# A change to a kernel

A Trainium2 kernel in Tile for eight cores. Each change is traced through the code before it is run; then its result is given, and at the end why.

## The inputs

From the reference program:

~~~python
kernel_name = 'mk_xattn_seq_d2_seqx_r2_84c247'
~~~

The reference program's inputs, by name, type and shape, before any split over the cores:

~~~text
x: bfloat16 [8, 224, 512]
ctx_1024: bfloat16 [8, 750, 512]
L0_xattn_W_qkv: bfloat16 [1536, 512]
L0_xattn_b_qkv: bfloat16 [1536]
L0_xattn_W_o: bfloat16 [512, 512]
L0_xattn_b_o: bfloat16 [512]
L0_xattn_ln_gamma: bfloat16 [512]
L0_xattn_ln_beta: bfloat16 [512]
L1_xattn_Wq: bfloat16 [512, 512]
L1_xattn_bq: bfloat16 [512]
L1_xattn_Wk: bfloat16 [512, 512]
L1_xattn_bk: bfloat16 [512]
L1_xattn_Wv: bfloat16 [512, 512]
L1_xattn_bv: bfloat16 [512]
L1_xattn_Wo: bfloat16 [512, 512]
L1_xattn_bo: bfloat16 [512]
L1_xattn_gamma: bfloat16 [512]
L1_xattn_beta: bfloat16 [512]
~~~

## The kernel

This version passes the check below.

~~~python
import concourse.tile as tile
import concourse.bass as bass
from concourse import mybir
from concourse.libnrt import PhysicalAddress
from concourse.masks import make_identity
from concourse.replica_groups import get_dma_mask_from_physical, logical_to_physical_core_id
def input_shard_spec():
    a = ("core_a", "core_b", "hbm")
    return {"x": (a, None, None), "ctx_1024": (a, None, None)}
KVN = [128, 128, 128, 128, 128, 110]
HALVES = [(0, 128), (128, 96)]
GROUPS = [(0, 1, 4, 5), (2, 3, 6, 7), (8, 9, 12, 13), (10, 11, 14, 15)]
SCALE = 1.0 / (32.0 ** 0.5)
def kernel(tc, ins, outs):
    nc = tc.nc
    bf = mybir.dt.bfloat16
    f32 = mybir.dt.float32
    AF = mybir.ActivationFunctionType
    ALU = mybir.AluOpType
    out = outs[0]
    import contextlib
    with contextlib.ExitStack() as es:
        sb = es.enter_context(tc.tile_pool(name="sbp", bufs=1))
        wk = es.enter_context(tc.tile_pool(name="wkp", bufs=2))
        ps_s = es.enter_context(tc.tile_pool(name="ps_s", bufs=2, space=bass.MemoryType.PSUM))
        ps_a = es.enter_context(tc.tile_pool(name="ps_a", bufs=1, space=bass.MemoryType.PSUM))
        ps_c = es.enter_context(tc.tile_pool(name="ps_c", bufs=1, space=bass.MemoryType.PSUM))
        ps_m = es.enter_context(tc.tile_pool(name="ps_m", bufs=2, space=bass.MemoryType.PSUM))
        ident = sb.tile([128, 128], bf, name="ident")
        make_identity(nc, ident[:])
        mhalf = sb.tile([128, 1], f32, name="mhalf")
        nc.gpsimd.memset(mhalf[:], -0.5)
        ctx_n = sb.tile([128, 6, 512], bf, name="ctx_n")
        x_n = sb.tile([128, 2, 512], bf, name="x_n")
        cx = ins["ctx_1024"]
        qkv = ins["L0_xattn_W_qkv"]
        c5 = cx[0, 0:640, :].rearrange("(k p) d -> p k d", p=128)
        wkn = sb.tile([128, 2, 512], bf, name="wkn")
        wqn = sb.tile([128, 2, 512], bf, name="wqn")
        wk_src = qkv[512:1024, :].rearrange("(t p) i -> p t i", p=128)
        wq_src = qkv[0:512, :].rearrange("(t p) i -> p t i", p=128)
        nc.sync.dma_start(out=wkn[:, 0, :], in_=wk_src[:, 0, :])
        nc.sync.dma_start(out=ctx_n[:, 0:2, :], in_=c5[:, 0:2, :])
        nc.sync.dma_start(out=ctx_n[:, 2:4, :], in_=c5[:, 2:4, :])
        nc.sync.dma_start(out=wqn[:, 0, :], in_=wq_src[:, 0, :])
        nc.sync.dma_start(out=x_n[:, 0, :], in_=ins["x"][0, 0:128, :])
        nc.sync.dma_start(out=ctx_n[:, 4, :], in_=c5[:, 4, :])
        nc.sync.dma_start(out=ctx_n[:110, 5, :], in_=cx[0, 640:750, :])
        nc.sync.dma_start(out=wkn[:, 1, :], in_=wk_src[:, 1, :])
        nc.sync.dma_start(out=x_n[:96, 1, :], in_=ins["x"][0, 128:224, :])
        nc.sync.dma_start(out=wqn[:, 1, :], in_=wq_src[:, 1, :])
        biasA_n = sb.tile([12, 128], bf, name="biasA_n")
        biasB_n = sb.tile([20, 128], bf, name="biasB_n")
        def row(ap):
            return ap.rearrange("(t p) -> t p", p=128)
        nc.gpsimd.dma_start(out=biasA_n[:], in_=row(ins["L0_xattn_b_qkv"][:]))
        for i, nm in enumerate(["L1_xattn_bq", "L1_xattn_bk", "L0_xattn_ln_gamma", "L0_xattn_ln_beta", "L1_xattn_bv"]):
            nc.gpsimd.dma_start(out=biasB_n[4 * i:4 * i + 4, :], in_=row(ins[nm][:]))
        BQ = [0, 12]
        BK = [4, 16]
        G0, B0 = 20, 24
        BV = [8, 28]
        WT = {}
        def loadw(nm, ap):
            t = sb.tile([128, 4, 512], bf, name="wt_" + nm)
            nc.sync.dma_start_transpose(out=t[:], in_=ap)
            WT[nm] = t
        WT["k0"] = sb.tile([128, 4, 512], bf, name="wt_k0")
        WT["q0"] = sb.tile([128, 4, 512], bf, name="wt_q0")
        def bcast(nm, ap, eng=None):
            t = sb.tile([128, 512], bf, name=nm)
            (eng or nc.sync).dma_start(out=t[:], in_=ap.partition_broadcast(128))
            return t
        loadw("v0", qkv[1024:1536, :])
        nc.sync.dma_start_transpose(out=WT["k0"][:, :, 256:512], in_=qkv[768:1024, :])
        nc.sync.dma_start_transpose(out=WT["q0"][:, :, 256:512], in_=qkv[256:512, :])
        loadw("k1", ins["L1_xattn_Wk"][:, :])
        loadw("o0", ins["L0_xattn_W_o"][:, :])
        bob = [bcast("bob0", ins["L0_xattn_b_o"][:])]
        loadw("q1", ins["L1_xattn_Wq"][:, :])
        loadw("v1", ins["L1_xattn_Wv"][:, :])
        bob.append(bcast("bob1", ins["L1_xattn_bo"][:]))
        gb0 = bcast("gb0", ins["L0_xattn_ln_gamma"][:])
        bb0 = bcast("bb0", ins["L0_xattn_ln_beta"][:])
        loadw("o1", ins["L1_xattn_Wo"][:, :])
        gb1 = bcast("gb1", ins["L1_xattn_gamma"][:])
        bb1 = bcast("bb1", ins["L1_xattn_beta"][:])
        P = []
        for i in range(24):
            t = sb.tile([128, 2, 4, 128], bf, name=f"P{i}")
            if i >= 12:
                nc.gpsimd.memset(t[:, :, :, 96:128], 0.0)
            P.append(t)
        pcount = [0]
        ctxT = sb.tile([128, 4, 768], bf, name="ctxT")
        xT = sb.tile([128, 4, 224], bf, name="xT")
        x1T = sb.tile([128, 4, 224], bf, name="x1T")
        biasT = sb.tile([128, 32], f32, name="biasT")
        KT = [sb.tile([128, 4, 768], bf, name=f"KT{l}") for l in range(2)]
        QT = [sb.tile([128, 4, 224], bf, name=f"QT{l}") for l in range(2)]
        V = [sb.tile([128, 6, 16, 33], bf, name=f"V{l}") for l in range(2)]
        for l in range(2):
            nc.gpsimd.memset(KT[l][:, :, 750:768], 0.0)
            nc.gpsimd.memset(V[l][:, :, :, 32:33], 1.0)
        def T(dst_ps, src, n):
            nc.tensor.transpose(dst_ps, src, ident[:n, :n])
        TAGS = {"m": ps_m, "s": ps_s, "c": ps_c, "av": ps_a}
        def pro_ps(tag):
            return TAGS[tag].tile([128, 4, 128], bf, name="ptr", tag=tag)
        def evac(dst, src, eng):
            if eng == 0:
                nc.vector.tensor_copy(dst, src)
            else:
                nc.scalar.copy(dst, src)
        def tr_ctx(k, eng, tag):
            n = KVN[k]
            pt = pro_ps(tag)
            for j in range(4):
                T(pt[:, j, :n], ctx_n[:n, k, j * 128:(j + 1) * 128], n)
            evac(ctxT[:, :, k * 128:k * 128 + n], pt[:, :, :n], eng)
        def tr_x(hf, eng, tag):
            q0, qn = HALVES[hf]
            pt = pro_ps(tag)
            for j in range(4):
                T(pt[:, j, :qn], x_n[:qn, hf, j * 128:(j + 1) * 128], qn)
            evac(xT[:, :, q0:q0 + qn], pt[:, :, :qn], eng)
        def tr_w(nm, src, t, eng, tag):
            pt = pro_ps(tag)
            for j in range(4):
                T(pt[:, j, :], src[:, t, j * 128:(j + 1) * 128], 128)
            evac(WT[nm][:, :, t * 128:(t + 1) * 128], pt[:], eng)
        def tr_bias(src, n, off, tag="c"):
            pt = TAGS[tag].tile([128, 20], bf, name="ptb", tag=tag)
            T(pt[:, :n], src[:, :], n)
            nc.vector.tensor_copy(biasT[:, off:off + n], pt[:, :n])
        KC = [(0, 512), (512, 238)]
        KC = [(0, 512), (512, 238), (0, 256), (256, 256)]
        def kproj(l, t, c, act=False):
            c0, cn = KC[c]
            pk = ps_m.tile([128, 512], f32, name="pk", tag="m")
            for j in range(4):
                nc.tensor.matmul(pk[:, :cn], WT[f"k{l}"][:, j, t * 128:(t + 1) * 128],
                                 ctxT[:, j, c0:c0 + cn], start=(j == 0), stop=(j == 3))
            bias = biasT[:, BK[l] + t:BK[l] + t + 1]
            if act:
                nc.scalar.activation(KT[l][:, t, c0:c0 + cn], pk[:, :cn], AF.Identity, bias=bias)
            else:
                nc.vector.tensor_scalar(KT[l][:, t, c0:c0 + cn], pk[:, :cn], bias, None, op0=ALU.add)
        def vproj(l, k, act=False):
            n = KVN[k]
            pv = ps_m.tile([128, 16, 32], f32, name="pv", tag="m")
            for j in range(4):
                nc.tensor.matmul(pv[:n], ctxT[:, j, k * 128:k * 128 + n], WT[f"v{l}"][:, j, :],
                                 start=(j == 0), stop=(j == 3))
            if act:
                nc.scalar.copy(V[l][:n, k, :, 0:32], pv[:n])
            else:
                nc.vector.tensor_copy(V[l][:n, k, :, 0:32], pv[:n])
        def qproj0(t, q0=0, q1=224, tag="c"):
            pq = TAGS[tag].tile([128, 224], f32, name="pq", tag=tag)
            for j in range(4):
                nc.tensor.matmul(pq[:, :q1 - q0], WT["q0"][:, j, t * 128:(t + 1) * 128], xT[:, j, q0:q1],
                                 start=(j == 0), stop=(j == 3))
            nc.vector.tensor_scalar(QT[0][:, t, q0:q1], pq[:, :q1 - q0], biasT[:, BQ[0] + t:BQ[0] + t + 1], None, op0=ALU.add)
        def qproj1(hf):
            q0, qn = HALVES[hf]
            pq = ps_c.tile([128, 4, 128], f32, name="pq1", tag="c")
            for t in range(4):
                for j in range(4):
                    nc.tensor.matmul(pq[:, t, :qn], WT["q1"][:, j, t * 128:(t + 1) * 128],
                                     x1T[:, j, q0:q0 + qn], start=(j == 0), stop=(j == 3))
            nc.vector.tensor_tensor(QT[1][:, :, q0:q0 + qn], pq[:, :, :qn],
                                    biasT[:, BQ[1]:BQ[1] + 4].unsqueeze(2).to_broadcast([128, 4, qn]), op=ALU.add)
        dens = sb.tile([128, 2, 2, 2, 8], f32, name="dens")
        res = {}
        pows = {}
        xr = {}
        ctxT_o = {(l, hf): sb.tile([128, 4, 128], bf, name=f"co{l}{hf}") for l in range(2) for hf in range(2)}
        STEPS = [(l, hf, sg, kind) for l in range(2) for hf in range(2) for sg in range(2) for kind in (0, 2, 1)]
        loc = {}
        def scores(i, parts):
            l, hf, sg, kind = STEPS[i]
            q0, qn = HALVES[hf]
            ss = {p: ps_s.tile([128, 2, 4, 128], f32, name=f"s{p}", tag="s") for p in parts}
            pp = {p: P[(2 * i + p) % len(P)] for p in parts}
            if kind < 2:
                seq = [(2 * sg + kind, k, k) for k in range(4)]
            else:
                seq = [(2 * sg + r, 4 + e, 2 * r + e) for r in range(2) for e in range(2)]
            for t, k, slot in seq:
                for g in range(4):
                    p = g // 2
                    if p not in parts:
                        continue
                    nc.tensor.matmul(ss[p][:, g % 2, slot, :qn], KT[l][32 * g:32 * g + 32, t, k * 128:(k + 1) * 128],
                                     QT[l][32 * g:32 * g + 32, t, q0:q0 + qn], start=True, stop=True,
                                     tile_position=(32 * g, 0))
                    loc[l, hf, 4 * t + g, k] = (pp[p], g % 2, slot)
            for p in parts:
                nc.scalar.activation(pp[p][:, :, :, :qn], ss[p][:, :, :, :qn], AF.Exp, scale=SCALE)
        avt = {}
        KORD = [[0, 1, 2, 3, 4, 5], [4, 5, 0, 1, 2, 3]]
        def av_part(l, hf, t, first, last, tag="av"):
            if first:
                avt[l, hf] = TAGS[tag].tile([128, 8, 33], f32, name="av", tag=tag)
            av = avt[l, hf]
            for h in range(4 * t, 4 * t + 4):
                for i, k in enumerate(KORD[t % 2]):
                    p, b, slot = loc[l, hf, h, k]
                    n = KVN[k]
                    nc.tensor.matmul(av[:, h % 8, :], p[:n, b, slot, :], V[l][:n, k, h, :], start=(i == 0), stop=(i == 5))
            if last:
                q0, qn = HALVES[hf]
                a = 0 if not first or t % 2 == 0 else 4
                z = 4 * (t % 2) + 4
                d = dens[:qn, l, hf, t // 2, a:z]
                nc.vector.reciprocal(d, av[:qn, a:z, 32])
                cn = wk.tile([128, 8, 32], bf, name="cn", tag="cn")
                nc.vector.tensor_tensor(cn[:qn, a:z], av[:qn, a:z, 0:32], d.unsqueeze(2).to_broadcast([qn, z - a, 32]), op=ALU.mult)
                cnt[l, hf, t] = (cn, [(2 * (t // 2) + x, x) for x in range(a // 4, z // 4)])
        cnt = {}
        def tc_part(l, hf, t):
            q0, qn = HALVES[hf]
            cn, js = cnt[l, hf, t]
            pool, tag = (ps_m, "m") if l == 1 and hf == 1 else (ps_c, "c")
            pt = pool.tile([128, 2, 128], bf, name="ptc", tag=tag)
            cf = cn[:].rearrange("p h d -> p (h d)")
            for i, (j, x) in enumerate(js):
                T(pt[:, i, :qn], cf[:qn, x * 128:(x + 1) * 128], qn)
            j0, jn = js[0][0], len(js)
            nc.vector.tensor_tensor(ctxT_o[l, hf][:, j0:j0 + jn, :qn], pt[:, :jn, :qn],
                                    biasT[:, BV[l] + j0:BV[l] + j0 + jn].unsqueeze(2).to_broadcast([128, jn, qn]), op=ALU.add)
        pot = {}
        def po_part(l, hf, js):
            q0, qn = HALVES[hf]
            if (l, hf) not in pot:
                pot[l, hf] = ps_c.tile([128, 512], f32, name="po", tag="c")
                if (l, hf) == (1, 1):
                    for i, part in enumerate(xr[1, 1]):
                        nc.tensor.matmul(pot[l, hf][:qn], ident[:qn, :qn], part[:qn], start=(i == 0), stop=False)
            po = pot[l, hf]
            for j in js:
                nc.tensor.matmul(po[:qn], ctxT_o[l, hf][:, j, :qn], WT[f"o{l}"][:, j, :],
                                 start=(j == 0 and (l, hf) != (1, 1)), stop=(j == 3))
            if not js:
                return
            if js[-1] == 3:
                ln_part(l, hf)
        lnx = {}
        def ln_part(l, hf):
            q0, qn = HALVES[hf]
            po = pot[l, hf]
            if (l, hf) == (1, 1):
                y = po
            else:
                y = wk.tile([128, 512], f32, name="y", tag="y")
                nc.vector.tensor_tensor(y[:qn], po[:qn], xr[l, hf][:qn], op=ALU.add)
            st = wk.tile([128, 6], f32, name="st", tag="st")
            nc.vector.bn_stats(st[:qn], y[:qn])
            mv = wk.tile([128, 2], f32, name="mv", tag="mv")
            nc.vector.bn_aggr(mv[:qn], st[:qn])
            ve = wk.tile([128, 1], f32, name="ve", tag="ve")
            nc.vector.tensor_scalar_add(ve[:qn], mv[:qn, 1:2], 1e-5)
            rs = wk.tile([128, 1], f32, name="rs", tag="rs")
            pows[l, hf] = nc.gpsimd.tensor_tensor(rs[:qn], ve[:qn], mhalf[:qn], op=ALU.pow)
            if l == 0:
                xh = wk.tile([128, 512], bf, name="xh", tag="xh")
                nc.vector.tensor_scalar(xh[:qn], y[:qn], mv[:qn, 0:1], rs[:qn], op0=ALU.subtract, op1=ALU.mult)
                lnx[hf] = xh
            else:
                yo = sb.tile([128, 512], bf, name=f"yo{hf}")
                tt = wk.tile([128, 512], f32, name="tt", tag="tt")
                if hf == 0:
                    nc.gpsimd.tensor_scalar(tt[:qn], y[:qn], mv[:qn, 0:1], rs[:qn], op0=ALU.subtract, op1=ALU.mult)
                    nc.gpsimd.tensor_tensor(tt[:qn], tt[:qn], gb1[:qn], op=ALU.mult)
                    nc.gpsimd.tensor_tensor(yo[:qn], tt[:qn], bb1[:qn], op=ALU.add)
                    res[hf] = yo
                    return
                for c in (slice(0, 256), slice(256, 512)):
                    nc.vector.scalar_tensor_tensor(tt[:qn, c], y[:qn, c], mv[:qn, 0:1], gb1[:qn, c], op0=ALU.subtract, op1=ALU.mult)
                for c in (slice(0, 256), slice(256, 512)):
                    nc.vector.scalar_tensor_tensor(yo[:qn, c], tt[:qn, c], rs[:qn], bb1[:qn, c], op0=ALU.mult, op1=ALU.add)
                res[hf] = yo
        def tx_part(hf, tag="av"):
            q0, qn = HALVES[hf]
            xh = lnx[hf]
            pt = TAGS[tag].tile([128, 4, 128], bf, name="ptx", tag=tag)
            for j in range(4):
                T(pt[:, j, :qn], xh[:qn, j * 128:(j + 1) * 128], qn)
            for j in range(4):
                nc.vector.tensor_scalar(x1T[:, j, q0:q0 + qn], pt[:, j, :qn], biasT[:, G0 + j:G0 + j + 1],
                                        biasT[:, B0 + j:B0 + j + 1], op0=ALU.mult, op1=ALU.add)
            t = sb.tile([128, 512], f32, name=f"xr1_{hf}")
            nc.gpsimd.tensor_tensor(t[:qn], xh[:qn], gb0[:qn], op=ALU.mult)
            nc.gpsimd.tensor_tensor(t[:qn], t[:qn], bb0b[:qn], op=ALU.add)
            xr[1, hf] = t
            if hf == 1:
                hi = sb.tile([128, 512], bf, name="xhi")
                lo = sb.tile([128, 512], bf, name="xlo")
                nc.gpsimd.tensor_copy(hi[:qn], t[:qn])
                nc.gpsimd.tensor_tensor(lo[:qn], t[:qn], hi[:qn], op=ALU.subtract)
                xr[1, hf] = (hi, lo)
        warm = sb.tile([128, 128], bf, name="warm")
        nc.vector.memset(warm[:], 0.5)
        wps = ps_a.tile([128, 128], f32, name="wps", tag="av")
        for hf, (q0, qn) in enumerate(HALVES):
            t = sb.tile([128, 512], f32, name=f"xr0_{hf}")
            nc.gpsimd.tensor_tensor(t[:qn], x_n[:qn, hf, :], bob[0][:qn], op=ALU.add)
            xr[0, hf] = t
        bb0b = sb.tile([128, 512], f32, name="bb0b")
        nc.gpsimd.tensor_tensor(bb0b[:], bb0[:], bob[1][:], op=ALU.add)
        S = lambda i: scores(i, (0, 1))
        S0 = lambda i: scores(i, (0,))
        S1 = lambda i: scores(i, (1,))
        AV = lambda l, hf, t: av_part(l, hf, t, t % 2 == 0, t % 2 == 1)
        K, VV, Q, TC, PO, TX, Q1 = kproj, vproj, qproj0, tc_part, po_part, tx_part, qproj1
        ALL = [0, 1, 2, 3]
        with tc.manual_schedule(engines={mybir.EngineType.PE}):
            def W(n, tag="m"):
                for _ in range(n):
                    wt = TAGS[tag].tile([128, 512], f32, name="wt", tag=tag)
                    nc.tensor.matmul(wt[:], ident[:], ctxT[:, 0, 0:512], start=True, stop=True)
            def H():
                wt = ps_m.tile([128, 512], f32, name="wt", tag="m")
                nc.tensor.matmul(wt[:, :256], ident[:], ctxT[:, 0, 0:256], start=True, stop=True)
            for _ in range(18):
                nc.tensor.matmul(wps[:], warm[:], warm[:], start=True, stop=True)
            tr_w("k0", wkn, 0, 0, "m")
            tr_ctx(0, 1, "s")
            tr_ctx(1, 0, "s")
            tr_bias(biasA_n, 12, 0, "m")
            tr_ctx(2, 1, "c")
            tr_ctx(3, 0, "av")
            K(0, 0, 2)
            tr_w("q0", wqn, 0, 1, "m")
            tr_x(0, 0, "s")
            K(0, 0, 3, True)
            Q(0, 0, 128, "c")
            tr_ctx(4, 1, "av")
            tr_ctx(5, 0, "m")
            S(0)
            tr_w("k0", wkn, 1, 0, "av")
            K(0, 0, 1); tr_x(1, 0, "c"); K(0, 1, 1); tr_w("q0", wqn, 1, 0, "av"); Q(0, 128, 224, "c"); VV(0, 0, True); Q(1); K(0, 1, 0)
            S(1)
            tr_bias(biasB_n, 20, 12); VV(0, 1, True); K(0, 2, 0)
            S(2)
            Q(2); VV(0, 2, True); K(0, 2, 1)
            S(3)
            K(0, 3, 1); Q(3); VV(0, 3, True)
            S(4)
            K(0, 3, 0); VV(0, 4, True)
            S(5)
            VV(0, 5, True); K(1, 0, 0)
            S(6)
            AV(0, 0, 0); AV(0, 0, 1); K(1, 0, 1)
            S(7)
            AV(0, 0, 2); TC(0, 0, 1); AV(0, 0, 3); K(1, 1, 0, True); TC(0, 0, 3)
            S(8)
            K(1, 1, 1, True); PO(0, 0, ALL)
            S(9)
            AV(0, 1, 0); K(1, 2, 0, True); AV(0, 1, 1); K(1, 2, 1, True)
            S(10)
            VV(1, 0); TX(0); K(1, 3, 0, True)
            S(11)
            TC(0, 1, 1); Q1(0); AV(0, 1, 2)
            S(12)
            AV(0, 1, 3); VV(1, 1)
            S(13)
            TC(0, 1, 3); VV(1, 2); PO(0, 1, ALL)
            S(14)
            VV(1, 3, True); K(1, 3, 1, True)
            S(15)
            VV(1, 4, True); VV(1, 5, True); TX(1, "m")
            S(16)
            AV(1, 0, 0); Q1(1)
            S(17)
            AV(1, 0, 1); av_part(1, 0, 2, True, False, "m")
            S0(18); H(); S1(18); av_part(1, 0, 3, False, True)
            S0(19); TC(1, 0, 1); H(); S1(19); H(); TC(1, 0, 3)
            S0(20); H(); S1(20); PO(1, 0, ALL)
            S0(21); AV(1, 1, 0); S1(21); H()
            S0(22); AV(1, 1, 1); S1(22); H(); H()
            S0(23); TC(1, 1, 1); av_part(1, 1, 2, True, True, "m"); S1(23); PO(1, 1, []); PO(1, 1, [0, 1])
            av_part(1, 1, 3, True, True)
            TC(1, 1, 2); W(2, "s")
            TC(1, 1, 3); PO(1, 1, [2]); W(1, "s")
            PO(1, 1, [3])
        ev = [sb.tile([128, 7, 512], bf, name=f"ev{hf}") for hf in range(2)]
        EV = [ev[0][:], ev[1][:96]]
        with tc.collective(replica_groups=[list(range(8))], shared_outs=EV, sems=2) as cc:
            for sig in cc.barrier_signals:
                tc.add_manual_dep(sig, pows[1, 0].ins.name, mybir.DependencyInfo(mybir.DependencyClass.NoSync, mybir.DependencyReason.DATA), reason="late")
            for hf, (q0, qn) in enumerate(HALVES):
                recv = cc.sems[hf]
                for arm in tc.SwitchCoreId([mybir.EngineType.Pool, mybir.EngineType.SP], n=128):
                    rank = arm.logical % 8
                    base = arm.logical - rank
                    root = logical_to_physical_core_id(base, arm.node_id_4)
                    if rank:
                        pa = PhysicalAddress.from_phys(root, node_id=arm.node_id_4)
                        mask = get_dma_mask_from_physical(arm.pa.phys, root)
                        cc.remote_dma(ev[hf][:qn, rank - 1, :], res[hf][:qn], remote_sem=recv,
                                      pid=pa.pnc, routing_id=pa.rid, dma_engine_mask=mask)
                    else:
                        inc = sum(bin(get_dma_mask_from_physical(
                            logical_to_physical_core_id(base + r, arm.node_id_4), root)).count("1") for r in range(1, 8))
                        if hf == 0:
                            cc.wait_entry_barrier(synchronizes=EV)
                        cc.wait_inc(recv, inc, acquire=[EV[hf]])
                        nc.sync.dma_start(out=out[0, q0:q0 + qn, :], in_=res[hf][:qn])
                        nc.sync.dma_start(out=out[1:8, q0:q0 + qn, :].rearrange("b p f -> p b f"), in_=ev[hf][:qn])
~~~

## The check

Each version is built for the chip and then run in the instruction-level simulator with its race detector on. The run must end, and the outputs must be finite and agree with the reference within bounds. A version can fail by a data race, a semaphore race, a deadlock, NaN or inf, wrong values, a read of memory that it has not written, or a refusal by the build. The simulator fills memory that was never written with NaN and refuses most reads of bytes that still belong to an earlier tile. Tile gives a tile its slot at its first write; tiles of one tag take their slots in the order in which the code first writes them, while other ready work may be reordered; a deadlock over slots is found when the kernel is built.

## Change 1, to the kernel above

~~~diff
--- before.py
+++ after.py
@@ -105,6 +105,7 @@
         def T(dst_ps, src, n):
             nc.tensor.transpose(dst_ps, src, ident[:n, :n])
         TAGS = {"m": ps_m, "s": ps_s, "c": ps_c, "av": ps_a}
+        ct = ["c"]
         def pro_ps(tag):
             return TAGS[tag].tile([128, 4, 128], bf, name="ptr", tag=tag)
         def evac(dst, src, eng):
@@ -164,7 +165,7 @@
             nc.vector.tensor_scalar(QT[0][:, t, q0:q1], pq[:, :q1 - q0], biasT[:, BQ[0] + t:BQ[0] + t + 1], None, op0=ALU.add)
         def qproj1(hf):
             q0, qn = HALVES[hf]
-            pq = ps_c.tile([128, 4, 128], f32, name="pq1", tag="c")
+            pq = TAGS[ct[0]].tile([128, 4, 128], f32, name="pq1", tag=ct[0])
             for t in range(4):
                 for j in range(4):
                     nc.tensor.matmul(pq[:, t, :qn], WT["q1"][:, j, t * 128:(t + 1) * 128],
@@ -172,6 +173,12 @@
             nc.vector.tensor_tensor(QT[1][:, :, q0:q0 + qn], pq[:, :, :qn],
                                     biasT[:, BQ[1]:BQ[1] + 4].unsqueeze(2).to_broadcast([128, 4, qn]), op=ALU.add)
         dens = sb.tile([128, 2, 2, 2, 8], f32, name="dens")
+        nc.gpsimd.memset(dens[:], 1.0)
+        ones = sb.tile([128, 1], f32, name="ones")
+        nc.gpsimd.memset(ones[:], 1.0)
+        xr1 = [sb.tile([128, 512], f32, name=f"xr1_{hf}") for hf in range(2)]
+        xhl = [sb.tile([128, 512], bf, name=n) for n in ("xhi", "xlo")]
+        yo_t = [sb.tile([128, 512], bf, name=f"yo{hf}") for hf in range(2)]
         res = {}
         pows = {}
         xr = {}
@@ -210,20 +217,20 @@
                     n = KVN[k]
                     nc.tensor.matmul(av[:, h % 8, :], p[:n, b, slot, :], V[l][:n, k, h, :], start=(i == 0), stop=(i == 5))
             if last:
-                q0, qn = HALVES[hf]
-                a = 0 if not first or t % 2 == 0 else 4
-                z = 4 * (t % 2) + 4
-                d = dens[:qn, l, hf, t // 2, a:z]
-                nc.vector.reciprocal(d, av[:qn, a:z, 32])
-                cn = wk.tile([128, 8, 32], bf, name="cn", tag="cn")
-                nc.vector.tensor_tensor(cn[:qn, a:z], av[:qn, a:z, 0:32], d.unsqueeze(2).to_broadcast([qn, z - a, 32]), op=ALU.mult)
-                cnt[l, hf, t] = (cn, [(2 * (t // 2) + x, x) for x in range(a // 4, z // 4)])
+                normalise(l, hf, t, av, 0 if not first or t % 2 == 0 else 4, 4 * (t % 2) + 4)
+        def normalise(l, hf, t, av, a, z):
+            q0, qn = HALVES[hf]
+            d = dens[:qn, l, hf, t // 2, a:z]
+            nc.vector.reciprocal(d, av[:qn, a:z, 32])
+            cn = wk.tile([128, 8, 32], bf, name="cn", tag="cn")
+            nc.vector.tensor_tensor(cn[:qn, a:z], av[:qn, a:z, 0:32], d.unsqueeze(2).to_broadcast([qn, z - a, 32]), op=ALU.mult)
+            cnt[l, hf, t] = (cn, [(2 * (t // 2) + x, x) for x in range(a // 4, z // 4)])
         cnt = {}
         def tc_part(l, hf, t):
             q0, qn = HALVES[hf]
             cn, js = cnt[l, hf, t]
-            pool, tag = (ps_m, "m") if l == 1 and hf == 1 else (ps_c, "c")
-            pt = pool.tile([128, 2, 128], bf, name="ptc", tag=tag)
+            tag = "m" if l == 1 and hf == 1 else ct[0]
+            pt = TAGS[tag].tile([128, 2, 128], bf, name="ptc", tag=tag)
             cf = cn[:].rearrange("p h d -> p (h d)")
             for i, (j, x) in enumerate(js):
                 T(pt[:, i, :qn], cf[:qn, x * 128:(x + 1) * 128], qn)
@@ -233,19 +240,22 @@
         pot = {}
         def po_part(l, hf, js):
             q0, qn = HALVES[hf]
-            if (l, hf) not in pot:
-                pot[l, hf] = ps_c.tile([128, 512], f32, name="po", tag="c")
-                if (l, hf) == (1, 1):
-                    for i, part in enumerate(xr[1, 1]):
-                        nc.tensor.matmul(pot[l, hf][:qn], ident[:qn, :qn], part[:qn], start=(i == 0), stop=False)
+            if not js or js[0] == 0:
+                if (l, hf) != (1, 1) or not js:
+                    pot[l, hf] = TAGS[ct[0]].tile([128, 512], f32, name="po", tag=ct[0])
+                if not js:
+                    seed_po()
+                    return
             po = pot[l, hf]
             for j in js:
                 nc.tensor.matmul(po[:qn], ctxT_o[l, hf][:, j, :qn], WT[f"o{l}"][:, j, :],
                                  start=(j == 0 and (l, hf) != (1, 1)), stop=(j == 3))
-            if not js:
-                return
-            if js[-1] == 3:
+            if js[-1] == 3 and (l, hf) != (1, 1):
                 ln_part(l, hf)
+        def seed_po():
+            qn = HALVES[1][1]
+            for i, part in enumerate(xhl):
+                nc.tensor.matmul(pot[1, 1][:qn], ident[:qn, :qn], part[:qn], start=(i == 0), stop=False)
         lnx = {}
         def ln_part(l, hf):
             q0, qn = HALVES[hf]
@@ -268,7 +278,7 @@
                 nc.vector.tensor_scalar(xh[:qn], y[:qn], mv[:qn, 0:1], rs[:qn], op0=ALU.subtract, op1=ALU.mult)
                 lnx[hf] = xh
             else:
-                yo = sb.tile([128, 512], bf, name=f"yo{hf}")
+                yo = yo_t[hf]
                 tt = wk.tile([128, 512], f32, name="tt", tag="tt")
                 if hf == 0:
                     nc.gpsimd.tensor_scalar(tt[:qn], y[:qn], mv[:qn, 0:1], rs[:qn], op0=ALU.subtract, op1=ALU.mult)
@@ -281,6 +291,43 @@
                 for c in (slice(0, 256), slice(256, 512)):
                     nc.vector.scalar_tensor_tensor(yo[:qn, c], tt[:qn, c], rs[:qn], bb1[:qn, c], op0=ALU.mult, op1=ALU.add)
                 res[hf] = yo
+        def exact_softmax():
+            ct[0] = "m"
+            for l in range(2):
+                for hf, (q0, qn) in enumerate(HALVES):
+                    if l == 1:
+                        qproj1(hf)
+                    for hb in range(2):
+                        av = ps_a.tile([128, 8, 33], f32, name="fav", tag="av")
+                        for h in range(8 * hb, 8 * hb + 8):
+                            t, g = h // 4, h % 4
+                            sc = ps_s.tile([128, 2, 512], f32, name="fs", tag="s")
+                            for c in range(2):
+                                nc.tensor.matmul(sc[:qn, c, :375], QT[l][32 * g:32 * g + 32, t, q0:q0 + qn],
+                                                 KT[l][32 * g:32 * g + 32, t, c * 375:(c + 1) * 375], start=True, stop=True,
+                                                 tile_position=(32 * g, 0))
+                            nm = wk.tile([128, 1], f32, name="nm", tag="nm")
+                            nc.vector.reduce_max(nm[:qn], sc[:qn, :, :375], axis=mybir.AxisListType.XY)
+                            nc.vector.tensor_scalar(nm[:qn], nm[:qn], -SCALE, None, op0=ALU.mult)
+                            pq = wk.tile([128, 2, 375], bf, name="fp", tag="fp")
+                            nc.scalar.activation(pq[:qn], sc[:qn, :, :375], AF.Exp, scale=SCALE, bias=nm[:qn])
+                            pf = pq[:].rearrange("p c k -> p (c k)")
+                            pt = ps_m.tile([128, 6, 128], bf, name="fpt", tag="m")
+                            pT = wk.tile([128, 6, 128], bf, name="fpT", tag="fpT")
+                            for k in range(6):
+                                T(pt[:KVN[k], k, :qn], pf[:qn, k * 128:k * 128 + KVN[k]], qn)
+                            nc.vector.tensor_copy(pT[:, 0:5, :qn], pt[:, 0:5, :qn])
+                            nc.vector.tensor_copy(pT[:110, 5, :qn], pt[:110, 5, :qn])
+                            for k in range(6):
+                                nc.tensor.matmul(av[:qn, h % 8, :], pT[:KVN[k], k, :qn], V[l][:KVN[k], k, h, :],
+                                                 start=(k == 0), stop=(k == 5))
+                        normalise(l, hf, 2 * hb + 1, av, 0, 8)
+                        tc_part(l, hf, 2 * hb + 1)
+                    if (l, hf) == (1, 1):
+                        seed_po()
+                    po_part(l, hf, [0, 1, 2, 3])
+                    if l == 0:
+                        tx_part(hf)
         def tx_part(hf, tag="av"):
             q0, qn = HALVES[hf]
             xh = lnx[hf]
@@ -290,13 +337,12 @@
             for j in range(4):
                 nc.vector.tensor_scalar(x1T[:, j, q0:q0 + qn], pt[:, j, :qn], biasT[:, G0 + j:G0 + j + 1],
                                         biasT[:, B0 + j:B0 + j + 1], op0=ALU.mult, op1=ALU.add)
-            t = sb.tile([128, 512], f32, name=f"xr1_{hf}")
+            t = xr1[hf]
             nc.gpsimd.tensor_tensor(t[:qn], xh[:qn], gb0[:qn], op=ALU.mult)
             nc.gpsimd.tensor_tensor(t[:qn], t[:qn], bb0b[:qn], op=ALU.add)
             xr[1, hf] = t
             if hf == 1:
-                hi = sb.tile([128, 512], bf, name="xhi")
-                lo = sb.tile([128, 512], bf, name="xlo")
+                hi, lo = xhl
                 nc.gpsimd.tensor_copy(hi[:qn], t[:qn])
                 nc.gpsimd.tensor_tensor(lo[:qn], t[:qn], hi[:qn], op=ALU.subtract)
                 xr[1, hf] = (hi, lo)
@@ -387,9 +433,22 @@
             PO(1, 1, [3])
         ev = [sb.tile([128, 7, 512], bf, name=f"ev{hf}") for hf in range(2)]
         EV = [ev[0][:], ev[1][:96]]
+        okt = sb.tile([128, 64], f32, name="okt")
+        okc = sb.tile([128, 1], f32, name="okc")
+        flag = sb.tile([1, 1], mybir.dt.int32, name="flag")
+        dv = dens[:].rearrange("p a b c d -> p (a b c d)")
+        nc.vector.tensor_scalar(okt[:], dv, 1e15, None, op0=ALU.is_le)
+        nc.vector.scalar_tensor_tensor(okt[:], dv, 1e-25, okt[:], op0=ALU.is_ge, op1=ALU.mult, accum_out=okc[:])
+        pf = ps_a.tile([1, 1], f32, name="pflag", tag="av")
+        nc.tensor.matmul(pf[:], ones[:], okc[:], start=True, stop=True)
+        nc.vector.tensor_scalar(flag[:], pf[:], 8191.5, None, op0=ALU.is_lt)
         with tc.collective(replica_groups=[list(range(8))], shared_outs=EV, sems=2) as cc:
             for sig in cc.barrier_signals:
                 tc.add_manual_dep(sig, pows[1, 0].ins.name, mybir.DependencyInfo(mybir.DependencyClass.NoSync, mybir.DependencyReason.DATA), reason="late")
+            unsafe = nc.values_load(flag[0:1, 0:1], min_val=0, max_val=1)
+            with tc.If(unsafe > 0):
+                exact_softmax()
+            ln_part(1, 1)
             for hf, (q0, qn) in enumerate(HALVES):
                 recv = cc.sems[hf]
                 for arm in tc.SwitchCoreId([mybir.EngineType.Pool, mybir.EngineType.SP], n=128):
~~~

### Trace

1. Hunks in order.
 - `ct = ["c"]`: a mutable tag holder. `qproj1`, `tc_part` and `po_part` read it.
 - `dens` gets a Pool memset to 1.0, and `ones` is added. `xr1`, `xhl` and `yo_t` hoist tiles that were formerly made inside `tx_part` and `ln_part`.
 - `av_part` tail moves into `normalise`.
 - `po_part` loses its `not in pot` test. Seeding moves to `seed_po`, and `ln_part(1, 1)` leaves `po_part`.
 - `exact_softmax` is new: tags `av`, `s`, `m`, and wk tags `nm`, `fp`, `fpT`.
 - The tail adds `okt`, `okc`, `flag`, a PSUM tile `pflag` (tag `av`), a register load, `tc.If` and then `ln_part(1, 1)`.

2. Main path through `po_part`. `PO(0, 0, ALL)`: `js[0] == 0`, the pair is not (1,1), so a fresh `po` is made on "c". `PO(1, 1, [])` allocates on "c", calls `seed_po()` and returns. `PO(1, 1, [0, 1])` enters the first `if`, skips allocation, and accumulates with `start` False. `[2]` and `[3]` skip the first `if`, and `js[-1] == 3` no longer normalises for (1,1). The seed reads `xhl`, the same objects that `hi, lo = xhl` fills in `TX(1, "m")`, and that call comes earlier in the code. The main sums are unchanged.

3. `normalise` in the main path. For t=1 the range is a=0, z=8. For (1,1,2) with first and last True it is a=0, z=4, and for (1,1,3) it is a=4, z=8. The old expression gave the same values. `cnt` is bound after the function is defined but before any call, so the closure resolves.

4. Are all bytes of `dens` written before the full read in `dv`? The shape is 2·2·2·8 = 64 columns. hf=1 reciprocals touch only 96 partitions; rows 96–127 keep the value of `nc.gpsimd.memset(dens[:], 1.0)`. Memset (Pool), reciprocals and the check (DVE) overlap on one tile, so Tile orders them.

5. Arithmetic of the flag. `okt` is 1 where dens ≤ 1e15, then is multiplied by dens ≥ 1e-25. A row sum of 64 in `okc`, times 128 partitions, gives 8192, exact in fp32. 8192 < 8191.5 is false, so flag is 0. Ordinary sums of about 750 exponentials put dens near 1e-3, well inside the range. Suppose `accum_out` combined in another way and gave less: the flag would become 1 and the exact path would run, so the answer depends on step 8 rather than on this. A NaN fails the comparison and also selects the exact path.

6. Operand rules. `pf` is [1,1] fp32 in PSUM, from a matmul with K=128 and N=1. DVE reads it and writes int32 into SBUF, which is legal. `okt` is in place with equal shapes, and all its inputs start at partition 0. No Pool instruction added here touches PSUM.

7. Slots outside the branch. `pflag` takes the only `av` slot after `av_part(1, 1, 3)`, whose readers are the reciprocal and multiply, both already issued in code; no later reader exists. `pot[1,1]` holds the only "c" slot until `ln_part(1, 1)` after the branch. Could anything in the branch ask for "c" and wait for ever? `ct[0] = "m"` is set first, so `qproj1`, `tc_part` and `po_part` go to "m"; `tx_part` uses "av". No request for "c" remains.

8. The branch, first trip l=0, hf=0, hb=0, h=0.
 - `sc` is [128,2,512] fp32, 4 KiB: c=0 and c=1 each fill one bank with 375 columns. 2·375 = 750 real keys, so the zero pad is not read.
 - Row tiles differ between heads, and PSUM warns about two row tiles in one bank. Consecutive heads use different `s` slots; h and h+2 share one, but the reuse waits for the max and the Exp of h.
 - `nm` is the max times -SCALE, so exp(SCALE·s + nm) is at most 1. `fp` is 750 contiguous elements.
 - Transposes: k=0..4 give 128 rows, k=5 gives 110 rows from 640:750. `fpt` is 1536 bytes, one bank. Runs are 128 or 96 long, even, on 256-byte steps, as the Trainium skill's PSUM page asks for 2-byte transposes.
 - Copies take `0:5` on all rows and `:110` for slot 5; the matmuls read exactly these.
 A middle trip, h=8 in hb=1: t=2, g=0, `av[:, 0]`, a new `fav` after `normalise` and `tc_part` of hb=0. `cnt` gives pairs (2,0),(3,1), matching the j indices of `ctxT_o`. Last trip (1,1): `seed_po` starts with `start=True` on `pot[1,1]`, discarding the main sum, and `po_part` adds four terms without normalising.

9. Is state spoiled by the main path before the branch recomputes? `QT[0]`, `KT`, `V`, `xr[0, hf]`, `WT` and `biasT` are not rewritten. `x1T`, `xr1` and `xhl` are rewritten by `tx_part` for l=0, before l=1 uses them through `qproj1`, `ln_part` and `seed_po`. `res[0]` is `yo_t[0]` on either path, because the hoist fixed its address. Had `yo` been made in the branch, an untaken branch would leave it empty; `yo_t` prevents this.

10. "m" has two slots. Within a head only `fpt` is live; between heads `ptc`, `po` and `pq1` each have their reader in the next few lines. No cycle appears.

11. Collective. The dependency on `pows[1, 0].ins` is added before `exact_softmax` rebinds that entry, so it names the main-path instruction. The branch never touches `ev`. `ln_part(1, 1)` follows the branch and sets `res[1]` before `remote_dma` reads it. Cores that disagree on the flag still send equal increments, since no remote send is inside the branch. How the builder treats `tc.If` inside `tc.collective` is not printed; `SwitchCoreId` already places control flow there.

12. Space. Old tiles come to about 184 KB; `fp`, `fpT`, `okt` and the small tiles add around 7 KB, against about 213 KB usable. PSUM stays at 4+1+1+2 banks, as every new tile fits its tag.

13. Weighing. No step left a fault. The riskiest new access is the read of `pot[1,1]` by `ln_part(1, 1)` across the conditional; `ct[0] = "m"` and the `(l, hf) != (1, 1) or not js` test keep that bank untouched except for its own reseed. The residual risk is a builder refusal around the conditional. The forecast is a pass.

Verdict before the run: it passes the check (chance of passing: 76 in 100).

### Result

The version passed the check.

## Why change 1 passed

A near version deadlocked:

~~~text
concourse.bass_interp.DeadlockException: Deadlock detected!
Tile ptc_1843 (needed by I-1844, InstMatmult from kernel.py::106) is waiting for a slot of tag 'c' of pool 'ps_c' (bufs=1); all of that tag's slots are held by po_1571.
Tile fpT_2133 (needed by I-2140, InstTensorCopy from kernel.py::317) is waiting for a slot of tag 'fpT' (without tag= or offset=, a tile's tag is its name) of pool 'wkp' (bufs=2); all of that tag's slots are held by fpT_2085, fpT_2109.
Tile fpt_2180 (needed by I-2182, InstMatmult from kernel.py::106) is waiting for a slot of tag 'm' of pool 'ps_m' (bufs=2); all of that tag's slots are held by fpt_2132, fpt_2156.
[cut]
~~~

From that version to this one:

~~~diff
--- before.py
+++ after.py
@@ -106,4 +106,5 @@
             nc.tensor.transpose(dst_ps, src, ident[:n, :n])
         TAGS = {"m": ps_m, "s": ps_s, "c": ps_c, "av": ps_a}
+        ct = ["c"]
         def pro_ps(tag):
             return TAGS[tag].tile([128, 4, 128], bf, name="ptr", tag=tag)
@@ -165,5 +166,5 @@
         def qproj1(hf):
             q0, qn = HALVES[hf]
-            pq = ps_c.tile([128, 4, 128], f32, name="pq1", tag="c")
+            pq = TAGS[ct[0]].tile([128, 4, 128], f32, name="pq1", tag=ct[0])
             for t in range(4):
                 for j in range(4):
@@ -229,6 +230,6 @@
             q0, qn = HALVES[hf]
             cn, js = cnt[l, hf, t]
-            pool, tag = (ps_m, "m") if l == 1 and hf == 1 else (ps_c, "c")
-            pt = pool.tile([128, 2, 128], bf, name="ptc", tag=tag)
+            tag = "m" if l == 1 and hf == 1 else ct[0]
+            pt = TAGS[tag].tile([128, 2, 128], bf, name="ptc", tag=tag)
             cf = cn[:].rearrange("p h d -> p (h d)")
             for i, (j, x) in enumerate(js):
@@ -242,5 +243,5 @@
             if not js or js[0] == 0:
                 if (l, hf) != (1, 1) or not js:
-                    pot[l, hf] = ps_c.tile([128, 512], f32, name="po", tag="c")
+                    pot[l, hf] = TAGS[ct[0]].tile([128, 512], f32, name="po", tag=ct[0])
                 if not js:
                     seed_po()
@@ -292,4 +293,5 @@
                 res[hf] = yo
         def exact_softmax():
+            ct[0] = "m"
             for l in range(2):
                 for hf, (q0, qn) in enumerate(HALVES):
~~~

The likeliest place to break was the single "c" slot. `PO(1, 1, [])` allocates `pot[1, 1]` there, and its last reader, `ln_part(1, 1)`, now stands after `with tc.If(unsafe > 0):`. A slot is released only after all accesses to its tile, and an `If` is scheduled as one unit. So any new "c" tile inside the branch needs a slot that only an instruction after the branch can free. This rule is Tile's, and the message applies it.

The near version's `tc_part`, `po_part` and `qproj1` asked for "c" inside `exact_softmax`. Its message shows `ptc_1843` waiting for tag 'c' of `ps_c` (bufs=1), held by `po_1571`. That is likely `pot[1, 1]` against the branch's first `ptc`, since earlier `po` tiles had readers before the branch. The waits of `fpT_2133` and `fpt_2180` likely follow from that block.

`ct[0] = "m"` at the head of `exact_softmax` moves those requests to `ps_m`. It runs after the main path was traced with "c", so only the branch changes. The (1,1) bank is not reallocated: `if (l, hf) != (1, 1) or not js:` skips it, and `seed_po()` restarts the same tile with `start=(i == 0)`. The two "m" slots suffice because each `ptc`, `po` and `pq1` is read soon after it is written.

On a chip. No chip run of this version is shown, and a pass in the simulator leaves that open.

The trace in hindsight. The forecast was right. Step 7 decided it: it named `pot[1,1]` as holder of the only "c" slot until after the branch, asked who inside requests "c", and closed on `ct[0] = "m"`. The near version's deadlock confirms that this was the real risk.

Recounted: 64 columns times 128 partitions is 8192; `fpt` is 6·128·2 = 1536 bytes; PSUM is 4+1+1+2 = 8 banks; the old tiles come to about 184 KB.

Step 11 left open how the builder treats `tc.If` inside `tc.collective`; the pass settles that it builds. Step 5 left the way `accum_out` combines open. The pass does not show which path the flag took, so whether the exact path was executed is not shown.

To carry over. When a conditional block is added while a single-slot PSUM tile written before it is still to be read after it, check every tile the block's helpers allocate for that same tag, including helpers shared with the main path.
